# A change to a kernel

A Trainium2 kernel in raw Bass. Each change is traced through the code before it is run; then its result is given, and at the end why.

## The inputs

From the reference program:

~~~python
kernel_name = 'mk_metaformer_d1_conv_nhwc128_d1a0ff'
_drawn_inputs = setup_inputs
def setup_inputs(seed: int = 0):
    np.random.seed(seed)
    _w = jnp.asarray
    def _rec_inputs():
        import jax
        import jax.numpy as jnp
        _gk = jax.random.key(seed)
        x = -0.0002091 + 1 * jax.random.normal(jax.random.fold_in(_gk, 1), (16, 112, 112, 128), jnp.float32)
        return x
    x = _rec_inputs()
    def _L0_conv_setup():
        import jax, jax.numpy as jnp
        import numpy as np
        WS = 7
        NH = 8
        C = 128
        HS = C // NH
        def _rel_index(ws):
            coords = np.stack(np.meshgrid(np.arange(ws), np.arange(ws), indexing='ij'), 0).reshape(2, -1)
            rel = coords[:, :, None] - coords[:, None, :] + (ws - 1)
            return jnp.asarray(rel[0] * (2 * ws - 1) + rel[1])
        key = jax.random.key(seed)
        ks = jax.random.split(key, 6)
        B, H, W = (16, 112, 112)
        s = 0.02
        return {'x': jax.random.normal(ks[0], (B, H, W, C), jnp.float32), 'w_q': jax.random.normal(ks[1], (C, C), jnp.float32) * s, 'w_k': jax.random.normal(ks[2], (C, C), jnp.float32) * s, 'w_v': jax.random.normal(ks[3], (C, C), jnp.float32) * s, 'w_o': jax.random.normal(ks[4], (C, C), jnp.float32) * s, 'b_o': jnp.zeros((C,), jnp.float32), 'rel_bias': jax.random.normal(ks[5], ((2 * WS - 1) ** 2, NH), jnp.float32) * s}
    _L0_conv_all = _L0_conv_setup()
    _L0_conv_in = {k: v for k, v in _L0_conv_all.items() if k in ('w_q', 'w_k', 'w_v', 'w_o', 'b_o', 'rel_bias', )}
    del _L0_conv_all
    def _L0_ffn_setup():
        import jax, jax.numpy as jnp
        import numpy as np
        BN_EPS = 1e-05
        key = jax.random.key(seed)
        k1, k2, k3 = jax.random.split(key, 3)
        B, T, I, H = (64, 2048, 128, 128)
        x = jax.random.normal(k1, (B, T, I), dtype=jnp.float32)
        W = jax.random.normal(k2, (H, I), dtype=jnp.float32) * (1.0 / np.sqrt(I))
        V = jnp.linalg.qr(jax.random.normal(k3, (H, H), dtype=jnp.float32))[0]
        gamma = jnp.ones((H,), dtype=jnp.float32)
        beta = jnp.zeros((H,), dtype=jnp.float32)
        return {'x': x, 'W': W, 'V': V, 'gamma': gamma, 'beta': beta}
    _L0_ffn_all = _L0_ffn_setup()
    _L0_ffn_in = {k: v for k, v in _L0_ffn_all.items() if k in ('W', 'V', 'gamma', 'beta', )}
    del _L0_ffn_all
    return {
        "x": x,
        "L0_conv_w_q": _L0_conv_in["w_q"],
        "L0_conv_w_k": _L0_conv_in["w_k"],
        "L0_conv_w_v": _L0_conv_in["w_v"],
        "L0_conv_w_o": _L0_conv_in["w_o"],
        "L0_conv_b_o": _L0_conv_in["b_o"],
        "L0_conv_rel_bias": _L0_conv_in["rel_bias"],
        "L0_ffn_W": _L0_ffn_in["W"],
        "L0_ffn_V": _L0_ffn_in["V"],
        "L0_ffn_gamma": _L0_ffn_in["gamma"],
        "L0_ffn_beta": _L0_ffn_in["beta"],
    }
def setup_inputs(seed=0):
    import zlib
    import numpy as np
    out = dict(_drawn_inputs(seed))
    spreads = {'L0_conv_b_o': (0.0, 0.1), 'L0_ffn_gamma': (1.0, 0.556), 'L0_ffn_beta': (0.0, 0.414)}
    factors = {'L0_conv_w_q': 8.0,
     'L0_conv_w_k': 8.0,
     'L0_conv_w_v': 8.0,
     'L0_conv_w_o': 8.0,
     'L0_conv_rel_bias': 8.0}
    for name, (base, spread) in spreads.items():
        noise = np.random.default_rng([zlib.crc32(name.encode()), seed]).standard_normal(out[name].shape)
        drawn = base * np.exp(spread * noise) if base else spread * noise
        out[name] = jnp.asarray(drawn.astype(out[name].dtype))
    for name, factor in factors.items():
        out[name] = (out[name] * factor).astype(out[name].dtype)
    return out
~~~

## The kernel

This version passes the check below. Parts that the changes do not touch are left out, as marked.

~~~python
from contextlib import ExitStack
import concourse.bass as bass
from concourse import mybir
F32 = mybir.dt.float32
BF16 = mybir.dt.bfloat16
I32 = mybir.dt.int32
ALU = mybir.AluOpType
ACT = mybir.ActivationFunctionType
AX_X = mybir.AxisListType.X
C = 128
NH, HS = 8, 16
WS = 7
N = WS * WS
NW = 16
PW = WS * NW
ST = NW * N
HP = NH // 2
SIDE = 2 * WS - 1
RUN = (WS - 1) * SIDE + WS
QR = 64 + N
N2 = 2 * N
HN = NH * N
GP = 2
WB = 2 * GP
DS = NW // (2 * GP)
SPC = ST // 14
VROW = NW * HP * 2 * HS * 2 // 2
REC = 2 * C
HALF = ST // 2
CS = 4
NG = 4
WARM = 16
LN1_EPS, LN2_EPS, BN_EPS = 1e-6, 1e-5, 1e-5
SAME = 1e-6
TINY = 1e-20
TILES = [(0, 4), (4, 7)]
SHARED = [("xT", 0, 1, 0, 0), ("xT", 1, 1, 0, 0), ("u", 0, -3, 0, 1), ("u", 1, -3, 0, 1),
          ("k", 0, 1, 1, 0), ("k", 1, 1, 1, 0), ("o", 0, -2, 1, 1), ("o", 1, -2, 1, 1),
          ("v", 0, 1, 2, 0), ("v", 1, 1, 2, 1),
          ("q", 0, 1, 3, 0), ("q", 1, 1, 3, 0), ("x2T", 0, -2, 3, 1), ("x2T", 1, -2, 3, 1)]
def at_strip(dram, strip):
    return dram[bass.ds(strip, 1)].rearrange("s p t c -> (s p) t c")
def at_least(eng, semaphore, value):
    if not (isinstance(value, int) and value <= 0):
        eng.wait_ge(semaphore, value)
def nth(half, par, ahead=0):
    return half + (par + ahead) // 2 + 1
def build(nc, images, x, w_q, w_k, w_v, w_o, b_o, rel_bias, ffn_w, ffn_wT, ffn_vT, gamma, beta, ident, x1_rec, out):
    NS = x.shape[0]
    with ExitStack() as ctx:
        def sb(name, shape, dt=F32):
            return ctx.enter_context(nc.sbuf_tensor(name, shape, dt))
        identity = sb("identity", [128, 128])
        minus_half = sb("minus_half", [128, 2, WS])
        acc1 = sb("acc1", [PW, WS, C])
        acc2 = sb("acc2", [PW, WS, C])
        phase_a(nc, NS, x, w_q, w_k, w_v, w_o, b_o, rel_bias, ffn_wT, ident, x1_rec, identity, minus_half, acc1, acc2)
        phase_b(nc, NS, 2 * NS // images, x1_rec, ffn_vT, gamma, beta, out, identity, minus_half, acc1, acc2)
def phase_a(nc, NS, x, w_q, w_k, w_v, w_o, b_o, rel_bias, ffn_wT, ident, x1_rec, identity, minus_half, acc1, acc2):
    with ExitStack() as ctx:
        def sb(name, shape, dt=F32):
            return ctx.enter_context(nc.sbuf_tensor(name, shape, dt))
        def sem(name):
            return ctx.enter_context(nc.semaphore(name))
# ... lines 65 to 72 left out
        bo = sb("bo", [PW, C])
# ... lines 74 to 76 left out
        rec = [sb(f"rec{i}", [PW, WS, REC]) for i in range(2)]
# ... lines 78 to 80 left out
        tok_var = sb("tok_var", [PW, 2, WS])
        rs = sb("rs", [PW, 2, WS])
        xn = sb("xn", [PW, WS, C])
        usq = sb("usq", [PW, WS, C])
        xT = sb("xT", [C, NW, N])
# ... lines 86 to 88 left out
        va = [sb(f"va{i}", [N2, 2, NW // 2, HP, 2, HS]) for i in range(2)]
        ones2 = sb("ones2", [N2, 2 * HS])
        ou = [sb(f"ou{i}", [C, ST]) for i in range(2)]
        den = [sb(f"den{i}", [C, ST]) for i in range(2)]
        dsp = sb("dsp", [NH * ST // SPC, SPC])
        rsp = sb("rsp", [NH * ST // SPC, SPC])
        rrow = sb("rrow", [NH, ST])
        rden = sb("rden", [C, ST])
        oT = sb("oT", [C, N, NW])
        x2T = sb("x2T", [C, ST])
        lg = [sb(f"lg{i}", [QR, HP, GP, N2]) for i in range(4)]
        mx = [sb(f"mx{i}", [QR, NH * GP]) for i in range(2)]
        pT = [sb(f"pT{i}", [N2, GP * HP * N2]) for i in range(2)]
        s_bank = ctx.enter_context(nc.psum_tensor("s_bank", [128, HP, 512], F32))
        p_bank = ctx.enter_context(nc.psum_tensor("p_bank", [128, GP, 512], F32))
        h_bank = [ctx.enter_context(nc.psum_tensor(f"h_bank{i}", [128, 512], F32)) for i in range(2)]
# ... lines 105 to 109 left out
        x_kept = [sem("x_kept0"), sem("x_kept1")]
        bo_added = sem("bo_added")
        va_in = [sem("va_in0"), sem("va_in1")]
        rec_out = [sem("rec_out0"), sem("rec_out1")]
        psum = {k: sem(f"{k}_psum") for k in ("xT", "k", "v", "q", "o", "x2T", "u", "D")}
        evac = {k: sem(f"{k}_evac") for k in ("xT", "k", "v", "q", "o", "x2T", "u", "av", "D")}
# ... lines 116 to 122 left out
        spread_in = sem("spread_in")
        rsp_ready = sem("rsp_ready")
        row_in = sem("row_in")
        rden_in = sem("rden_in")
# ... lines 127 to 130 left out
        var_ready = sem("var_ready")
        rs_ready = sem("rs_ready")
        xn_ready = sem("xn_ready")
# ... lines 134 to 136 left out
        def exists(strip):
            return (not isinstance(strip, int)) or 0 <= strip < NS
        def wait_bank(eng, s, use):
            u, back = use, s
            while True:
# ... lines 142 to 148 left out
                if exists(back + rel):
                    eng.wait_ge(evac[what], 2 * (back + rel) + part + 1)
                    return
        def bodies(eng, body):
            for s in range(-3, 4):
                body(s // 2, s % 2)
            with eng.Fori(2, NS // 2 - 2) as half:
                body(half, 0)
                body(half, 1)
            for s in range(NS - 4, NS + 4):
                body(s // 2, s % 2)
        block = ctx.enter_context(nc.Block())
        @block.sync
        def _(sp):
            for dst, src in ((w_in["q"], w_q), (w_in["k"], w_k), (w_in["v"], w_v), (w_in["u"], ffn_wT), (wo, w_o),
                             (identity, ident)):
                sp.dma_start(dst[:, :], src).then_inc(consts, 16)
            sp.dma_start(bo[:, :], bass.AP(b_o.tensor, b_o.offset, [[0, PW], [1, C]])).then_inc(consts, 16)
            sp.wait_ge(setup, NSETUP)
            for i in range(2):
                for t in range(WS):
                    src = bass.AP(rel_bias.tensor, rel_bias.offset + SIDE * t, [[1, WS], [SIDE ** 2, NH], [1, RUN]])
                    sp.dma_start(bias_runs[64 * i + WS * t:64 * i + WS * t + WS, :, 0:RUN], src).then_inc(consts, 16)
            sp.dma_start(xs[0][:, :, :], at_strip(x, 0)).then_inc(x_in[0], 16)
            def body(half, par):
                s = 2 * half + par
                if exists(s - 3):
                    sp.wait_ge(evac["u"], 2 * (s - 2))
                    sp.dma_start(at_strip(x1_rec, s - 3), rec[1 - par][:, :, :]).then_inc(rec_out[1 - par], 16)
                if exists(s + 4):
                    at_least(sp, xn_ready, s + 3)
                    sp.dma_start(xs[par][:, :, :], at_strip(x, s + 4)).then_inc(x_in[par], 16)
                if exists(s - 1):
                    sp.wait_ge(evac["D"], DS * s)
                    sp.dma_start(dsp[:, :],
                                 den[1 - par][0:C:HS, :].rearrange("h (k e) -> h k e", e=SPC)).then_inc(spread_in, 16)
                    if exists(s - 3):
                        sp.wait_ge(rec_out[1 - par], 16 * nth(half, par, -3))
                    sp.dma_start(rec[1 - par][:, :, 0:C], at_strip(x, s - 1)).then_inc(x_kept[1 - par], 16)
                    sp.wait_ge(rsp_ready, s)
                    sp.dma_start(rrow[:, :].rearrange("h (k e) -> h k e", e=SPC),
                                 rsp[:, :]).then_inc(row_in, 16)
                    sp.wait_ge(row_in, 16 * s)
                    sp.dma_start(rden[:, :],
                                 rrow[:, None, :].to_broadcast([NH, HS, ST])).then_inc(rden_in, 16)
                if exists(s + 1):
                    sp.wait_ge(evac["v"], 2 * (s + 2))
                    for h in range(2):
                        for i in range(2):
                            sp.dma_start(va[1 - par][h * N:h * N + N, i, :, :, :, :],
                                         vv[i * N:i * N + N, h, :, :, :, :]).then_inc(va_in[1 - par], 16)
            bodies(sp, body)
            for i in range(2):
                sp.wait_ge(rec_out[i], 16 * (NS // 2))
        @block.gpsimd
        def _(pool):
            nc.gpsimd.memset(bias_runs[:, :, :], 0.0).then_inc(setup, 1)
            nc.gpsimd.memset(minus_half[:, :, :], -0.5).then_inc(setup, 1)
            nc.gpsimd.memset(eps[:, 0, :], C * LN1_EPS).then_inc(setup, 1)
            nc.gpsimd.memset(eps[:, 1, :], C * LN2_EPS).then_inc(setup, 1)
            nc.gpsimd.memset(vv[:, :, :, :, :, :], 0.0).then_inc(setup, 1)
            nc.gpsimd.memset(bn[:, :, :, :], 1.0).then_inc(setup, 1)
            nc.gpsimd.memset(acc1[:, :, :], 0.0).then_inc(setup, 1)
            nc.gpsimd.memset(acc2[:, :, :], 0.0).then_inc(setup, 1)
            nc.gpsimd.memset(ones2[:, 0:HS], 0.0).then_inc(setup, 1)
            nc.gpsimd.memset(ones2[:, HS:2 * HS], 1.0).then_inc(setup, 1)
            pool.wait_ge(setup, NSETUP - 2)
            nc.gpsimd.memset(ones2[0:N, 0:HS], 1.0).then_inc(setup, 1)
            nc.gpsimd.memset(ones2[0:N, HS:2 * HS], 0.0).then_inc(setup, 1)
            pool.wait_ge(setup, NSETUP)
            def body(half, par):
                s = 2 * half + par
                for d in range(DS):
                    if d == 0 and exists(s - 2):
                        pool.wait_ge(rden_in, 16 * (s - 1))
                        pool.wait_ge(evac["av"], DS * (s - 1))
                        at_least(pool, psum["o"], 2 * (s - 2))
                        nc.gpsimd.tensor_tensor(oT[:, :, :].rearrange("c n w -> c w n"),
                                                ou[par][:, :].rearrange("c (w n) -> c w n", n=N),
                                                rden[:, :].rearrange("c (w n) -> c w n", n=N),
                                                ALU.mult).then_inc(oT_ready, 1)
                    if d == 1 and exists(s - 4):
                        pool.wait_ge(usq_ready, s - 3)
                        at_least(pool, acc2_done, s - 4)
                        nc.gpsimd.tensor_tensor(acc2[:, :, :], acc2[:, :, :], usq[:, :, :],
                                                ALU.add).then_inc(acc2_done, 1)
                    if d == 2 and exists(s - 3):
                        pool.wait_ge(evac["u"], 2 * (s - 2))
                        at_least(pool, acc1_done, s - 3)
                        nc.gpsimd.tensor_tensor(acc1[:, :, :], acc1[:, :, :], rec[1 - par][:, :, C:REC],
                                                ALU.add).then_inc(acc1_done, 1)
                    if d == 3 and (exists(s + 3) or exists(s - 2)):
                        pool.wait_ge(var_ready, s + 4)
                        at_least(pool, xn_ready, min(s + 3, NS) if isinstance(s, int) else s + 3)
                        at_least(pool, evac["u"], 2 * (s - 2))
                        nc.gpsimd.tensor_tensor(rs[:, :, :], tok_var[:, :, :], minus_half[0:PW, :, :],
                                                ALU.pow).then_inc(rs_ready, 1)
                    if exists(s):
                        pool.wait_ge(max_ready, DS * s + d + 1)
                        lv = lg[d][:, :, :, :].rearrange("p j g (h m) -> p (j g h) m", m=N)
                        nc.gpsimd.tensor_tensor(lv, lv, mx[d % 2][:, :, None].to_broadcast([QR, NH * GP, N]),
                                                ALU.subtract).then_inc(shifted, 1)
            bodies(pool, body)
        @block.tensor
        def _(pe):
            pe.wait_ge(consts, 16 * NCONST)
            pe.wait_ge(setup, NSETUP)
            pe.wait_ge(made, 2)
            for k, w in enumerate("qkvu"):
# ... lines 258 to 260 left out
            def shared(s, par, use):
# ... lines 262 to 268 left out
                if what == "xT":
                    pe.wait_ge(xn_ready, strip + 1)
                    for t in range(lo, hi):
                        mm = nc.tensor.transpose(dst[:, (t - lo) * PW:(t - lo + 1) * PW], xn[:, t, :],
                                                 identity[0:PW, 0:PW])
                elif what in ("q", "k"):
                    if what == "k":
                        pe.wait_ge(evac["xT"], 2 * (strip + 1))
                    mm = nc.tensor.matmul(dst[:, 0:ST // 2], (wq if what == "q" else wk)[:, :],
                                          xT[:, part * NW // 2:(part + 1) * NW // 2, :], start=True, stop=True)
# ... lines 279 to 285 left out
                    for t in range(lo, hi):
                        mm = nc.tensor.matmul(dst[0:PW, (t - lo) * C:(t - lo + 1) * C],
                                              oT[:, t * WS:(t + 1) * WS, :], wo[:, :], start=True, stop=True)
                elif what == "x2T":
                    pe.wait_ge(evac["o"], 2 * strip + part + 1)
                    for t in range(lo, hi):
                        mm = nc.tensor.transpose(dst[:, (t - lo) * PW:(t - lo + 1) * PW], rec[par][:, t, 0:C],
                                                 identity[0:PW, 0:PW])
                else:
                    pe.wait_ge(evac["x2T"], 2 * strip + part + 1)
                    for t in range(lo, hi):
                        mm = nc.tensor.matmul(dst[0:PW, (t - lo) * C:(t - lo + 1) * C], x2T[:, t * PW:(t + 1) * PW],
                                              wu[:, :], start=True, stop=True)
                mm.then_inc(psum[what], 1)
            def body(half, par):
                s = 2 * half + par
                for d in range(DS):
                    late = s if d >= 2 else s - 1
                    b = DS * s + d - 2
                    if exists(late):
                        pe.wait_ge(shifted, b + 1)
                        for g in range(GP):
                            at_least(pe, evac["D" if g else "av"], b)
                            for j in range(HP):
                                mm = nc.tensor.transpose(p_bank[0:N2, g, 128 * j:128 * j + QR],
                                                         lg[(d - 2) % 4][:, j, g, :], identity[0:QR, 0:QR])
                        mm.then_inc(t_psum, 1)
                    for use in range(len(SHARED)):
                        if SHARED[use][3:] == (d, 0):
                            shared(s, par, use)
                    if exists(s):
                        if d == 0:
                            pe.wait_ge(evac["q"], 2 * (s + 1))
                            pe.wait_ge(evac["k"], 2 * (s + 1))
                        at_least(pe, biased, DS * s + d)
                        for g in range(GP):
                            for i in range(2):
                                w = WB * d + 2 * g + i
                                for j in range(HP):
                                    mm = nc.tensor.matmul(s_bank[64 * i:64 * i + N, j, N2 * g:N2 * g + N2],
                                                          qT[par][32 * j:32 * j + 32, N * w:N * w + N],
                                                          kB[par][32 * j:32 * j + 32, w, :, :], start=True, stop=True,
                                                          skip_group_check=True, tile_position=(32 * j, 64 * i))
                        mm.then_inc(s_psum, 1)
                    if exists(late):
                        pe.wait_ge(p_ready, b + 1)
                        if d == 2:
                            pe.wait_ge(va_in[par], 16 * 4 * nth(half, par))
                        vals = va[par if d >= 2 else 1 - par]
                        for w in range(WB):
                            for j in range(HP):
                                col = ((w // 2 * HP + j) * 2 + w % 2) * N
                                mm = nc.tensor.matmul(p_bank[32 * j:32 * j + 32, 0, N * w:N * w + N],
                                                      vals[:, w % 2, GP * ((d - 2) % 4) + w // 2, j, :, :],
                                                      pT[d % 2][:, col:col + N], start=True, stop=True,
                                                      skip_group_check=True, tile_position=(0, 32 * j))
                        mm.then_inc(av_psum, 1)
                        for j in range(HP):
                            mm = nc.tensor.matmul(p_bank[32 * j:32 * j + 32, 1, 0:WB * N], ones2[:, :],
                                                  pT[d % 2][:, :].rearrange("p (g j e) -> p g j e", g=GP, j=HP)[:, :, j, :],
                                                  start=True, stop=True, skip_group_check=True,
                                                  tile_position=(0, 32 * j))
                        mm.then_inc(psum["D"], 1)
                    for use in range(len(SHARED)):
                        if SHARED[use][3:] == (d, 1):
                            shared(s, par, use)
            bodies(pe, body)
        @block.scalar
        def _(act):
            def read_shared(half, par, use):
                s = 2 * half + par
                what, part, rel, d, _ = SHARED[use]
                strip = s + rel
                if what in ("o", "u") or not exists(strip):
                    return
                src = h_bank[use % 2]
                act.wait_ge(psum[what], 2 * strip + part + 1)
                lo, hi = TILES[part % 2]
                cols = slice(part * (ST // 2), (part + 1) * (ST // 2))
                if what == "xT":
                    if part == 0:
                        at_least(act, psum["q"], 2 * strip)
                    ins = nc.scalar.activation(xT[:, :, lo * WS:hi * WS],
                                               src[:, 0:(hi - lo) * PW].rearrange("p (n w) -> p w n", w=NW), ACT.Copy)
                elif what == "q":
                    if part == 0:
                        at_least(act, s_psum, DS * (strip - 1))
                    ins = nc.scalar.activation(qT[1 - par][:, cols], src[:, 0:ST // 2], ACT.Copy,
                                               scale=float(HS) ** -0.5)
                elif what == "k":
                    if part == 0:
                        at_least(act, s_psum, DS * (strip - 1))
                    for h in range(2):
                        ins = nc.scalar.activation(kB[1 - par][:, part * NW // 2:(part + 1) * NW // 2, h, :],
                                                   src[:, 0:ST // 2].rearrange("p (w n) -> p w n", n=N), ACT.Copy,
                                                   scale=mask[:, h:h + 1])
                elif what == "v":
                    if part == 0:
                        if exists(strip - 1):
                            act.wait_ge(va_in[par], 16 * 4 * nth(half, par))
                        at_least(act, av_psum, DS * (strip - 1))
                    places = [[VROW, N2], [VROW // 2 + HS, 2], [2 * HS, NW], [1, HS]]
                    ins = nc.scalar.activation(
                        bass.AP(vv, part * VROW // 4, places),
                        src[0:N2, :].rearrange("p (h e d) -> p h e d", h=2, d=HS), ACT.Copy)
                else:
                    if part == 0:
                        at_least(act, psum["u"], 2 * strip)
                    ins = nc.scalar.activation(x2T[:, lo * PW:hi * PW], src[:, 0:(hi - lo) * PW], ACT.Copy)
                ins.then_inc(evac[what], 1)
            def body(half, par):
                s = 2 * half + par
                for d in range(DS):
                    late = s if d >= 2 else s - 1
                    b = DS * s + d - 2
                    if exists(late):
                        act.wait_ge(t_psum, b + 1)
                        at_least(act, psum["D"], b - 1)
                        nc.scalar.activation(pT[d % 2][:, :].rearrange("p (w n) -> p w n", n=N),
                                             p_bank[0:N2, :, :].rearrange("p g (w n) -> p (g w) n", n=64)[:, :, 0:N],
                                             ACT.Exp).then_inc(p_ready, 1)
                    for use in range(len(SHARED)):
                        if SHARED[use][3:] == (d, 0):
                            read_shared(half, par, use)
                    if exists(late):
                        batch_cols = slice(WB * N * ((d - 2) % 4), WB * N * ((d - 2) % 4 + 1))
                        act.wait_ge(av_psum, b + 1)
                        if d == 2:
                            at_least(act, oT_ready, s - 1)
                        nc.scalar.activation(ou[par if d >= 2 else 1 - par][:, batch_cols], p_bank[:, 0, 0:WB * N],
                                             ACT.Copy).then_inc(evac["av"], 1)
                        act.wait_ge(psum["D"], b + 1)
                        if d == 2:
                            at_least(act, spread_in, 16 * (s - 1))
                        nc.scalar.activation(den[par if d >= 2 else 1 - par][:, batch_cols], p_bank[:, 1, 0:WB * N],
                                             ACT.Copy).then_inc(evac["D"], 1)
                    if d == 0 and exists(s + 2):
                        act.wait_ge(rs_ready, s + 3)
                        at_least(act, psum["xT"], 2 * (s + 2))
                        for t in range(WS):
                            ins = nc.scalar.activation(xn[:, t, :], xs[par][:, t, :], ACT.Copy, scale=rs[:, 0, t:t + 1])
                        ins.then_inc(xn_ready, 1)
                    if d == 2 and exists(s - 3):
                        act.wait_ge(evac["u"], 2 * (s - 2))
                        at_least(act, acc2_done, s - 3)
                        nc.scalar.activation(usq[:, :, :], rec[1 - par][:, :, C:REC], ACT.Square).then_inc(usq_ready, 1)
                    for use in range(len(SHARED)):
                        if SHARED[use][3:] == (d, 1):
                            read_shared(half, par, use)
            act.wait_ge(setup, NSETUP)
            act.wait_ge(made, NMADE)
            bodies(act, body)
        @block.vector
        def _(dve):
            dve.wait_ge(consts, 16 * NCONST)
            root = float(C) ** 0.5
            nc.vector.tensor_scalar(center[:, :], identity[:, :], -1.0 / C, root, ALU.add, ALU.mult).then_inc(made, 1)
            nc.vector.memset(s_bank[:, :, :], 0.0).then_inc(made, 1)
            nc.vector.tensor_copy(bias[:, :, :].rearrange("p j (h t r) -> p (j h) t r", h=2, t=WS),
# ... lines 445 to 453 left out
            nc.vector.tensor_copy(wv[:, :].rearrange("c (h j d) -> c h j d", h=2, d=HS),
                                  h_bank[0][:, C:2 * C].rearrange("c (h d j) -> c h j d", h=2, d=HS)).then_inc(made, 1)
            nc.vector.tensor_copy(wu[:, :], h_bank[1][:, C:2 * C]).then_inc(made, 1)
            def ln1(half, par, lo, hi):
                if not exists(2 * half + par + 3):
                    return
                if lo == 0:
                    dve.wait_ge(x_in[1 - par], 16 * nth(half, par, 3))
                for t in range(lo, hi):
                    ins = nc.vector.bn_stats(bn[:, 0, t, :], xs[1 - par][:, t, :])
                if hi == WS:
                    ins.then_inc(bn1_ready, 1)
            def ln2(s, par):
                if not exists(s - 2):
                    return
                dve.wait_ge(evac["o"], 2 * (s - 1))
                for t in range(WS):
                    ins = nc.vector.bn_stats(bn[:, 1, t, :], rec[par][:, t, 0:C])
                ins.then_inc(bn2_ready, 1)
            def statistics(s):
                if not (exists(s + 3) or exists(s - 2)):
                    return
                if exists(s + 3):
                    dve.wait_ge(bn1_ready, s + 4)
                if exists(s - 2):
                    dve.wait_ge(bn2_ready, s - 1)
                done = 4 * (s + 3)
                TT = nc.vector.tensor_tensor
                halves = bn[:, :, :, :].rearrange("p l t (h k) -> p l t h k", h=2)
                TT(st[0][:, :, :], halves[:, :, :, 0, 1], halves[:, :, :, 1, 1], ALU.subtract).then_inc(st_steps, 1)
                TT(st[1][:, :, :], halves[:, :, :, 0, 2], halves[:, :, :, 1, 2], ALU.add).then_inc(st_steps, 1)
                dve.wait_ge(st_steps, done + 1)
                nc.vector.scalar_tensor_tensor(st[2][:, :, :], st[0][:, :, :], C / 4.0, st[0][:, :, :], ALU.mult,
                                               ALU.mult).then_inc(st_steps, 1)
                dve.wait_ge(st_steps, done + 2)
                TT(st[3][:, :, :], st[1][:, :, :], eps[:, :, :], ALU.add).then_inc(st_steps, 1)
                dve.wait_ge(st_steps, done + 4)
                at_least(dve, rs_ready, s + 3)
                TT(tok_var[:, :, :], st[2][:, :, :], st[3][:, :, :], ALU.add).then_inc(var_ready, 1)
            def read_shared(half, par, use):
                s = 2 * half + par
                what, part, rel, d, _ = SHARED[use]
                strip = s + rel
                if what not in ("o", "u") or not exists(strip):
                    return
                lo, hi = TILES[part]
                src = h_bank[use % 2][0:PW, 0:(hi - lo) * C].rearrange("p (t c) -> p t c", c=C)
                dve.wait_ge(psum[what], 2 * strip + part + 1)
                if what == "o":
                    if part == 0:
                        dve.wait_ge(bo_added, strip + 1)
                    nc.vector.tensor_tensor(rec[par][:, lo:hi, 0:C], src, rec[par][:, lo:hi, 0:C],
                                            ALU.add).then_inc(evac["o"], 1)
                else:
                    if part == 0:
                        dve.wait_ge(rs_ready, s + 3)
                        at_least(dve, acc1_done, strip - 1)
                        at_least(dve, usq_ready, strip - 1)
                    nc.vector.tensor_tensor(rec[1 - par][:, lo:hi, C:REC], src,
                                            rs[:, 1, lo:hi, None].to_broadcast([PW, hi - lo, C]),
                                            ALU.mult).then_inc(evac["u"], 1)
            def body(half, par):
                s = 2 * half + par
                for d in range(DS):
                    b = DS * s + d
                    if d == 0 and exists(s - 2):
                        dve.wait_ge(x_kept[par], 16 * nth(half, par, -2))
                        nc.vector.tensor_tensor(rec[par][:, :, 0:C], rec[par][:, :, 0:C],
                                                bo[:, None, :].to_broadcast([PW, WS, C]), ALU.add).then_inc(bo_added, 1)
                    if d == 3 and exists(s - 1):
                        dve.wait_ge(spread_in, 16 * s)
                        at_least(dve, row_in, 16 * (s - 1))
                        at_least(dve, rden_in, 16 * (s - 1))
                        at_least(dve, oT_ready, s - 1)
                        nc.vector.reciprocal(rsp[:, :], dsp[:, :]).then_inc(rsp_ready, 1)
                    if exists(s):
                        dve.wait_ge(s_psum, b + 1)
                        at_least(dve, t_psum, b - 3)
                        nc.vector.tensor_tensor(lg[d][:, :, :, :],
                                                s_bank[0:QR, :, 0:GP * N2].rearrange("p j (g e) -> p j g e", g=GP),
                                                bias[:, :, None, :].to_broadcast([QR, HP, GP, N2]),
                                                ALU.add).then_inc(biased, 1)
                        dve.wait_ge(biased, b + 1)
                        at_least(dve, shifted, b - 1)
                        nc.vector.tensor_reduce(mx[d % 2][:, :],
                                                lg[d][:, :, :, :].rearrange("p j g (h m) -> p (j g h) m", m=N),
                                                AX_X, ALU.max).then_inc(max_ready, 1)
                    if d == 0:
                        ln1(half, par, 0, 3)
                    if d == 1:
                        ln1(half, par, 3, WS)
                    if d == 2:
                        ln2(s, par)
                        statistics(s)
                    for use in range(len(SHARED)):
                        if SHARED[use][3:] == (d, 1):
                            read_shared(half, par, use)
            bodies(dve, body)
NCONST = 7 + 2 * WS
NSETUP = 12
NMADE = 9
def phase_b(nc, NS, SEGS, x1_rec, ffn_vT, gamma, beta, out, identity, minus_half, acc1, acc2):
    COLS = 128 * NG
    HALVES = 2
    HC = COLS // HALVES
    CHUNKS = HALF // CS
    WCH = WARM // CS
    TOKENS = float(NS * ST)
    recs = x1_rec.rearrange("s p t c -> (s p t) c").rearrange("(g p u) c -> p g u c", g=NG, u=HALF)
    outs = out.rearrange("(g p u) c -> p g u c", g=NG, u=HALF)
    with ExitStack() as ctx:
        def sb(name, shape, dt=F32):
            return ctx.enter_context(nc.sbuf_tensor(name, shape, dt))
        def sem(name):
            return ctx.enter_context(nc.semaphore(name))
# ... lines 569 to 599 left out
        bank = [ctx.enter_context(nc.psum_tensor(f"bbank{i}", [128, 512], F32)) for i in range(8)]
# ... lines 601 to 620 left out
            def __init__(self, p):
                self.warm = p is None
                self.p = p
                self.n = WCH if self.warm else CHUNKS
                self.offset = CHUNKS - WCH if self.warm else 0
                self.base = 0 if self.warm else WCH + CHUNKS * p
                self.tail_base = 0 if self.warm else CHUNKS * p
            def loads(self, b, q):
                if self.warm:
                    return 1
                return self.p * ((CHUNKS - b + 3) // 4) + 2 + whole(q, b, 4)
            def stores(self, par, q):
                return self.p * (CHUNKS // 2) + 1 + whole(q, par, 2)
        def whole(q, rest, by):
            return (q - rest) // by if isinstance(q, int) else q4[0] * (4 // by) + (q4[1] + q[1] - rest) // by
        q4 = [None, 0]
        def bodies(eng, ps, body):
            first, last = 4, 4 * ((ps.n - 3) // 4)
            if ps.warm or last - first < 8:
                for q in range(-1, ps.n + 1):
                    body(ps, q, q % 4)
                return
            for q in range(-1, first):
                body(ps, q, q % 4)
            with eng.Fori(first // 4, last // 4) as i:
                for k in range(4):
                    q4[:] = [i, k]
                    body(ps, 4 * i + k, k)
            for q in range(last, ps.n + 1):
                body(ps, q, q % 4)
# ... lines 651 to 662 left out
        def has(ps, q):
            return (not isinstance(q, int)) or 0 <= q < ps.n
        def after(q, d):
            return q + d if isinstance(q, int) else ("after", d)
        block = ctx.enter_context(nc.Block())
        @block.sync
        def _(sp):
            for dst, src in ((vT, ffn_vT), (g_col, gamma), (b_col, beta)):
                sp.dma_start(dst[:, :], src).then_inc(par_in, 16)
            def body(ps, q, k4):
                first = isinstance(q, int) and q == -1
                if has(ps, q + 2) or first:
                    for d in ((1, 2) if first else (2,)):
                        b = (k4 + d) % 4
                        starts = isinstance(q, int) and q + d < 4
                        if ps.warm or (isinstance(ps.p, int) and starts):
                            at_least(sp, z_psum, HALVES * CS * (ps.base + (0 if starts else q + d - 3)))
                        else:
                            sp.wait_ge(yo_ready, CS * (ps.tail_base + (0 if starts else q + d - 3)))
                        sp.dma_start(xr[b][:, :, :, :],
                                     recs[:, :, bass.ds(CS * (ps.offset + q + d), CS), :]).then_inc(x_in[b], 16)
                if has(ps, q - 1) and not ps.warm:
                    par = (k4 - 1) % 2
                    sp.wait_ge(yo_ready, CS * (ps.tail_base + q))
                    sp.dma_start(outs[:, :, bass.ds(CS * (q - 1), CS), :], yo[par][:, :, :, :]).then_inc(out_done[par], 16)
            def one_pass(ps):
                bodies(sp, ps, body)
                if not ps.warm:
                    for par in range(2):
                        sp.wait_ge(out_done[par], 16 * (ps.p + 1) * (CHUNKS // 2))
                        sp.sem_inc(pass_written, 1)
            passes(sp, one_pass)
        @block.tensor
        def _(pe):
            pe.wait_ge(prep, 1)
            for k, acc in enumerate((acc1, acc2)):
                for t in range(WS):
                    mm = nc.tensor.matmul(p_bank[k][:, 0:1], acc[:, t, :], ones_col[:, :], start=(t == 0), stop=(t == WS - 1))
                mm.then_inc(prep_psum, 1)
            pe.wait_ge(par_in, 16 * 3)
            nc.tensor.transpose(yT_bank[0][:, 0:C], vT[:, :], identity[:, :]).then_inc(prep_psum, 1)
            pe.wait_ge(prep, 16)
            nc.tensor.transpose(yT_bank[1][:, 0:C], v_a[:, :], identity[:, :]).then_inc(prep_psum, 1)
            pe.wait_ge(prep, 17)
            def turn_in(k4, k, h):
                for i in range(2):
                    nc.tensor.matmul(z_bank[h][k % 2][:, 128 * i:128 * i + 128], xr[k4][:, 2 * h + i, k, C:REC],
                                     identity[:, :], is_transpose=True, start=(i == 0), stop=False, skip_group_check=True)
            def body(ps, q, k4):
                par = k4 % 2
                for k in range(CS):
                    step = CS * (ps.base + q) + k
                    if k == CS - 1 and has(ps, q + 1):
                        b = (k4 + 1) % 4
                        pe.wait_ge(x_in[b], 16 * ps.loads(b, after(q, 1)))
                    for h in range(HALVES):
                        if has(ps, q):
                            if isinstance(q, int) and q == 0 and k == 0 and h == 0:
                                pe.wait_ge(start_ready, 1 if ps.warm else ps.p + 2)
                            at_least(pe, y_ready, HALVES * step + h - 1)
                            nc.tensor.matmul(z_bank[h][k % 2][:, 0:HC], v_aT[:, :],
                                             y[:, (par * CS + k - 1) % (2 * CS), HC * h:HC * h + HC],
                                             start=False, stop=True, skip_group_check=True).then_inc(z_psum, 1)
                        if k < CS - 1 and has(ps, q):
                            turn_in(k4, k + 1, h)
                        if k == CS - 1 and has(ps, q + 1):
                            turn_in((k4 + 1) % 4, 0, h)
                    if not ps.warm and has(ps, q if k else q - 1):
                        done = CS * (ps.tail_base + q) + k
                        use = (k - 1) % 2
                        at_least(pe, yo_ready, done - 2)
                        if k == 0:
                            pe.wait_ge(y_ready, HALVES * step)
                        for g in range(NG):
                            mm = nc.tensor.transpose(yT_bank[use][:, 128 * g:128 * g + 128],
                                                     y[:, (par * CS + k - 1) % (2 * CS), 128 * g:128 * g + 128],
                                                     identity[:, :])
                        mm.then_inc(yT_psum, 1)
            def one_pass(ps):
                bodies(pe, ps, body)
                if not ps.warm:
                    pe.wait_ge(dmax_ready, ps.p + 1)
                    nc.tensor.transpose(p_bank[0][0:1, 0:128], dmax[:, :], identity[:, :]).then_inc(dmax_psum, 1)
            passes(pe, one_pass)
        @block.scalar
        def _(act):
            def body(ps, q, k4):
                par = k4 % 2
                if not has(ps, q):
                    return
                for k in range(CS):
                    for h in range(HALVES):
                        idx = (CS * (ps.base + q) + k) * HALVES + h
                        act.wait_ge(z_psum, idx + 1)
                        nc.scalar.activation(y[:, par * CS + k, HC * h:HC * h + HC], z_bank[h][k % 2][:, 0:HC],
                                             ACT.Sigmoid, bias=c_col[:, :], scale=a_col[:, :]).then_inc(y_ready, 1)
            def one_pass(ps):
                bodies(act, ps, body)
            act.wait_ge(prep, 17)
            passes(act, one_pass)
        @block.gpsimd
        def _(pool):
            pool.wait_ge(prep, 6)
            nc.gpsimd.tensor_scalar(w_ve[:, :], var[:, :], BN_EPS, None, ALU.add).then_inc(w_ve_ready, 1)
            pool.wait_ge(w_ve_ready, 1)
            nc.gpsimd.tensor_tensor(w_rs[:, :], w_ve[:, :], minus_half[:, 0, 0:1], ALU.pow).then_inc(prep, 1)
# ... lines 769 to 805 left out
            def body(ps, q, k4):
                if ps.warm:
                    return
                for k in range(CS):
                    if not has(ps, q if k else q - 1):
                        continue
                    before = q if k else after(q, -1)
                    chunk = k4 if k else (k4 - 1) % 4
                    done = CS * (ps.tail_base + q) + k
                    use = (k - 1) % 2
                    dve.wait_ge(yT_psum, done)
                    if k == 1 and not (isinstance(q, int) and q < 2 and isinstance(ps.p, int) and ps.p == 0):
                        stores = ps.stores(chunk % 2, before if isinstance(before, int) else after(q, 0)) - 1
                        dve.wait_ge(out_done[chunk % 2], 16 * stores)
                    nc.vector.tensor_tensor(yo[chunk % 2][:, :, (k - 1) % CS, :],
                                            yT_bank[use][:, :].rearrange("p (g c) -> p g c", c=C),
                                            xr[chunk][:, :, (k - 1) % CS, 0:C], ALU.add).then_inc(yo_ready, 1)
# ... lines 823 to 849 left out
def kernel(**inputs):
# ... lines 851 to 854 left out
    B, H, W, _ = x.shape
    NS = B * H * W // ST
# ... lines 857 to 869 left out
    args = [nc.dram_tensor(k, v.shape, mybir.dt.from_np(v.dtype), kind="ExternalInput").ap() for k, v in arrays.items()]
    x1_rec = nc.dram_tensor("x1_rec", (NS, PW, WS, REC), F32, kind="Internal").ap()
    out = nc.dram_tensor("out", (NS * ST, C), F32, kind="ExternalOutput").ap()
# ... lines 873 to 876 left out
~~~

## The check

Each version is built for the chip and then run in the instruction-level simulator with its race detector on. The run must end, and the outputs must be finite and agree with the reference within bounds. A version can fail by a data race, a semaphore race, a deadlock, NaN or inf, wrong values, a read of memory that it has not written, or a refusal by the build. The simulator fills memory that was never written with NaN and refuses most reads of bytes that still belong to an earlier tile. The race detector takes semaphore waits and drains, with what follows from them, as order. Queue order serves between TensorE's matmuls and transposes, except in the row-tile case below; on another engine it does not order a compute instruction's write after an earlier compute instruction's read, whatever the distance. It also counts as data races, when nothing orders them, two engines on one PSUM bank and 32-partition quadrant, reads included; two matmuls from different row tiles of one tiling mode into one bank and quadrant; and two Pool instructions in which different Q7 cores both read or both write the same 16 partitions, the cores being counted from each operand's start partition. A wait on an engine's compute instruction covers its earlier compute instructions. Most reads of SBUF or PSUM bytes last written under another tensor's name are refused, padding included.

## Change 1, to the kernel above

~~~diff
--- before.py
+++ after.py
@@ -34,10 +34,10 @@
 SAME = 1e-6
 TINY = 1e-20
 TILES = [(0, 4), (4, 7)]
-SHARED = [("xT", 0, 1, 0, 0), ("xT", 1, 1, 0, 0), ("u", 0, -3, 0, 1), ("u", 1, -3, 0, 1),
-          ("k", 0, 1, 1, 0), ("k", 1, 1, 1, 0), ("o", 0, -2, 1, 1), ("o", 1, -2, 1, 1),
-          ("v", 0, 1, 2, 0), ("v", 1, 1, 2, 1),
-          ("q", 0, 1, 3, 0), ("q", 1, 1, 3, 0), ("x2T", 0, -2, 3, 1), ("x2T", 1, -2, 3, 1)]
+SHARED = [("xT", 0, 1, 0, 0), ("xT", 1, 1, 0, 0), ("x2T", 0, -3, 0, 1), ("x2T", 1, -3, 0, 1),
+          ("k", 0, 1, 1, 0), ("k", 1, 1, 1, 0), ("u", 0, -3, 1, 1), ("u", 1, -3, 1, 1),
+          ("v", 0, 1, 2, 0), ("o", 0, -2, 2, 1), ("o", 1, -2, 2, 1),
+          ("q", 0, 1, 3, 0), ("q", 1, 1, 3, 0), ("v", 1, 1, 3, 1)]
 def at_strip(dram, strip):
     return dram[bass.ds(strip, 1)].rearrange("s p t c -> (s p) t c")
 def at_least(eng, semaphore, value):
@@ -92,7 +92,7 @@
         den = [sb(f"den{i}", [C, ST]) for i in range(2)]
         dsp = sb("dsp", [NH * ST // SPC, SPC])
         rsp = sb("rsp", [NH * ST // SPC, SPC])
-        rrow = sb("rrow", [NH, ST])
+        rows = nc.dram_tensor("rden_rows", (NH, ST), F32, kind="Internal").ap()
         rden = sb("rden", [C, ST])
         oT = sb("oT", [C, N, NW])
         x2T = sb("x2T", [C, ST])
@@ -172,25 +172,25 @@
             sp.dma_start(xs[0][:, :, :], at_strip(x, 0)).then_inc(x_in[0], 16)
             def body(half, par):
                 s = 2 * half + par
+                if exists(s - 1):
+                    sp.wait_ge(evac["D"], DS * s)
+                    sp.dma_start(dsp[:, :], den[1 - par][0:C:HS, :].rearrange("h (k e) -> h k e", e=SPC))\
+                        .then_inc(spread_in, 16)
                 if exists(s - 3):
                     sp.wait_ge(evac["u"], 2 * (s - 2))
                     sp.dma_start(at_strip(x1_rec, s - 3), rec[1 - par][:, :, :]).then_inc(rec_out[1 - par], 16)
+                if exists(s - 1):
+                    sp.wait_ge(rsp_ready, s)
+                    sp.dma_start(rows.rearrange("h (k e) -> (h k) e", e=SPC), rsp[:, :]).then_inc(row_in, 16)
+                    sp.wait_ge(row_in, 16 * s)
+                    sp.dma_start(rden[:, :], bass.AP(rows.tensor, rows.offset, [[ST, NH], [0, HS], [1, ST]]))\
+                        .then_inc(rden_in, 16)
+                    if exists(s - 3):
+                        sp.wait_ge(rec_out[1 - par], 16 * nth(half, par, -3))
+                    sp.dma_start(rec[1 - par][:, :, 0:C], at_strip(x, s - 1)).then_inc(x_kept[1 - par], 16)
                 if exists(s + 4):
                     at_least(sp, xn_ready, s + 3)
                     sp.dma_start(xs[par][:, :, :], at_strip(x, s + 4)).then_inc(x_in[par], 16)
-                if exists(s - 1):
-                    sp.wait_ge(evac["D"], DS * s)
-                    sp.dma_start(dsp[:, :],
-                                 den[1 - par][0:C:HS, :].rearrange("h (k e) -> h k e", e=SPC)).then_inc(spread_in, 16)
-                    if exists(s - 3):
-                        sp.wait_ge(rec_out[1 - par], 16 * nth(half, par, -3))
-                    sp.dma_start(rec[1 - par][:, :, 0:C], at_strip(x, s - 1)).then_inc(x_kept[1 - par], 16)
-                    sp.wait_ge(rsp_ready, s)
-                    sp.dma_start(rrow[:, :].rearrange("h (k e) -> h k e", e=SPC),
-                                 rsp[:, :]).then_inc(row_in, 16)
-                    sp.wait_ge(row_in, 16 * s)
-                    sp.dma_start(rden[:, :],
-                                 rrow[:, None, :].to_broadcast([NH, HS, ST])).then_inc(rden_in, 16)
                 if exists(s + 1):
                     sp.wait_ge(evac["v"], 2 * (s + 2))
                     for h in range(2):
@@ -219,7 +219,7 @@
             def body(half, par):
                 s = 2 * half + par
                 for d in range(DS):
-                    if d == 0 and exists(s - 2):
+                    if d == 1 and exists(s - 2):
                         pool.wait_ge(rden_in, 16 * (s - 1))
                         pool.wait_ge(evac["av"], DS * (s - 1))
                         at_least(pool, psum["o"], 2 * (s - 2))
@@ -227,27 +227,27 @@
                                                 ou[par][:, :].rearrange("c (w n) -> c w n", n=N),
                                                 rden[:, :].rearrange("c (w n) -> c w n", n=N),
                                                 ALU.mult).then_inc(oT_ready, 1)
-                    if d == 1 and exists(s - 4):
+                    if d == 2 and exists(s - 4):
                         pool.wait_ge(usq_ready, s - 3)
                         at_least(pool, acc2_done, s - 4)
                         nc.gpsimd.tensor_tensor(acc2[:, :, :], acc2[:, :, :], usq[:, :, :],
                                                 ALU.add).then_inc(acc2_done, 1)
-                    if d == 2 and exists(s - 3):
+                    if d == 3 and exists(s - 3):
                         pool.wait_ge(evac["u"], 2 * (s - 2))
                         at_least(pool, acc1_done, s - 3)
                         nc.gpsimd.tensor_tensor(acc1[:, :, :], acc1[:, :, :], rec[1 - par][:, :, C:REC],
                                                 ALU.add).then_inc(acc1_done, 1)
-                    if d == 3 and (exists(s + 3) or exists(s - 2)):
-                        pool.wait_ge(var_ready, s + 4)
-                        at_least(pool, xn_ready, min(s + 3, NS) if isinstance(s, int) else s + 3)
-                        at_least(pool, evac["u"], 2 * (s - 2))
-                        nc.gpsimd.tensor_tensor(rs[:, :, :], tok_var[:, :, :], minus_half[0:PW, :, :],
-                                                ALU.pow).then_inc(rs_ready, 1)
                     if exists(s):
                         pool.wait_ge(max_ready, DS * s + d + 1)
                         lv = lg[d][:, :, :, :].rearrange("p j g (h m) -> p (j g h) m", m=N)
                         nc.gpsimd.tensor_tensor(lv, lv, mx[d % 2][:, :, None].to_broadcast([QR, NH * GP, N]),
                                                 ALU.subtract).then_inc(shifted, 1)
+                    if d == 0 and (exists(s + 2) or exists(s - 3)):
+                        pool.wait_ge(var_ready, s + 3)
+                        at_least(pool, xn_ready, min(s + 2, NS) if isinstance(s, int) else s + 2)
+                        at_least(pool, evac["u"], 2 * (s - 3))
+                        nc.gpsimd.tensor_tensor(rs[:, :, :], tok_var[:, :, :], minus_half[0:PW, :, :],
+                                                ALU.pow).then_inc(rs_ready, 1)
             bodies(pool, body)
         @block.tensor
         def _(pe):
@@ -419,19 +419,19 @@
                             at_least(act, spread_in, 16 * (s - 1))
                         nc.scalar.activation(den[par if d >= 2 else 1 - par][:, batch_cols], p_bank[:, 1, 0:WB * N],
                                              ACT.Copy).then_inc(evac["D"], 1)
-                    if d == 0 and exists(s + 2):
+                    if d == 2 and exists(s + 2):
                         act.wait_ge(rs_ready, s + 3)
                         at_least(act, psum["xT"], 2 * (s + 2))
                         for t in range(WS):
                             ins = nc.scalar.activation(xn[:, t, :], xs[par][:, t, :], ACT.Copy, scale=rs[:, 0, t:t + 1])
                         ins.then_inc(xn_ready, 1)
-                    if d == 2 and exists(s - 3):
+                    for use in range(len(SHARED)):
+                        if SHARED[use][3:] == (d, 1):
+                            read_shared(half, par, use)
+                    if d == 3 and exists(s - 3):
                         act.wait_ge(evac["u"], 2 * (s - 2))
                         at_least(act, acc2_done, s - 3)
                         nc.scalar.activation(usq[:, :, :], rec[1 - par][:, :, C:REC], ACT.Square).then_inc(usq_ready, 1)
-                    for use in range(len(SHARED)):
-                        if SHARED[use][3:] == (d, 1):
-                            read_shared(half, par, use)
             act.wait_ge(setup, NSETUP)
             act.wait_ge(made, NMADE)
             bodies(act, body)
@@ -516,10 +516,6 @@
                 s = 2 * half + par
                 for d in range(DS):
                     b = DS * s + d
-                    if d == 0 and exists(s - 2):
-                        dve.wait_ge(x_kept[par], 16 * nth(half, par, -2))
-                        nc.vector.tensor_tensor(rec[par][:, :, 0:C], rec[par][:, :, 0:C],
-                                                bo[:, None, :].to_broadcast([PW, WS, C]), ALU.add).then_inc(bo_added, 1)
                     if d == 3 and exists(s - 1):
                         dve.wait_ge(spread_in, 16 * s)
                         at_least(dve, row_in, 16 * (s - 1))
@@ -538,16 +534,20 @@
                         nc.vector.tensor_reduce(mx[d % 2][:, :],
                                                 lg[d][:, :, :, :].rearrange("p j g (h m) -> p (j g h) m", m=N),
                                                 AX_X, ALU.max).then_inc(max_ready, 1)
-                    if d == 0:
-                        ln1(half, par, 0, 3)
-                    if d == 1:
-                        ln1(half, par, 3, WS)
-                    if d == 2:
-                        ln2(s, par)
-                        statistics(s)
+                    if d == 0 and exists(s - 2):
+                        dve.wait_ge(x_kept[par], 16 * nth(half, par, -2))
+                        nc.vector.tensor_tensor(rec[par][:, :, 0:C], rec[par][:, :, 0:C],
+                                                bo[:, None, :].to_broadcast([PW, WS, C]), ALU.add).then_inc(bo_added, 1)
                     for use in range(len(SHARED)):
                         if SHARED[use][3:] == (d, 1):
                             read_shared(half, par, use)
+                    if d == 1:
+                        ln1(half, par, 0, 3)
+                    if d == 2:
+                        ln1(half, par, 3, WS)
+                    if d == 3:
+                        ln2(s, par)
+                        statistics(s)
             bodies(dve, body)
 NCONST = 7 + 2 * WS
 NSETUP = 12
~~~

### Trace

1. The diff, hunk by hunk.
 - `SHARED`: `x2T` goes from rel -2 at (3,1) to rel -3 at (0,1). `u` goes to (1,1), `o` to (2,1), `v` part 1 to (3,1). This affects `h_bank[use % 2]`.
 - `rrow` in SBUF becomes DRAM `rden_rows`.
 - `block.sync` body: spread first, then the record store, rows, `rden`, the kept x, and the `xs` prefetch.
 - Pool: `oT` moves to d 1, `acc2` to d 2, `acc1` to d 3, and `rs` to the end of d 0 with counts one lower.
 - Scalar: `xn` moves to d 2, and `usq` to d 3 after the shared reads.
 - Vector: the `bo` add moves after the max; `ln1` moves to d 1 and 2; `ln2` and `statistics` move to d 3, after the shared reads.

2. Bank alternation. The new uses 0 to 13 are xT0, xT1, x2T0, x2T1, k0, k1, u0, u1, v0, o0, o1, q0, q1, v1. There are still fourteen, so the parity carries over to the next body. v0 is on bank 0, o0 on 1, o1 on 0, q0 on 1, q1 on 0 and v1 on 1. Producer and consumer both index `use % 2`. List order agrees with (d, stage) order. `wait_bank` is partly left out; its printed end uses `evac[what]` at `2 * (back + rel) + part + 1`, which takes the new rel from the table.

3. DRAM rows. SPC = 784/56... more exactly ST/14 = 784/14 = 56, so `rsp` is [112, 56]. `rows` viewed as `(h k) e` is [112, 56], and the read pattern [[784, 8],[0, 16],[1, 784]] gives 128 rows of 784 for `rden`. A repeated source is legal. The read waits `row_in` 16·s. The next write waits `rsp_ready`, whose reciprocal waited `rden_in` 16·(s-1), so the previous read is over. The row bytes are written before they are read, and this closes.

4. Is `rden` overwritten under the Pool multiply? `rsp_ready` s comes after `at_least(dve, oT_ready, s - 1)`. Pool's body s at d 1 gives the (s-1)th `oT_ready` for strip s-2, and it waits `rden_in` 16·(s-1) from the previous sync body. No cycle forms. Scalar's overwrite of `ou[par]` at d 2 waits `oT_ready` s-1. Closed by that line.

5. The `rs` counts. The first Pool instance is s = -2 (`exists(0)`), giving count 1 = s+3. `statistics` first runs at s = -3 and gives `var_ready` 1 = s+4; Pool at s = -2 waits s+3 = 1. A middle trip, s = 10: Pool waits `var_ready` 13, made in body 9 from `ln1` strip 12 and `ln2` strip 7. `xn` strip 12 waits `rs_ready` 13, and `u` strip 7 at d 1 also waits 13. At the end, s = NS+2, the wait is NS+5, and `statistics(NS+1)` supplies NS+5. `tok_var` is rewritten in body s after `rs_ready` s+3. These counts agree.

6. Sync order and deadlock. In body s the spread needs `evac["D"]` 4s, reached at d 1. The store needs `evac["u"]` 2(s-2), reached at d 1. `rsp_ready` s is at Vector d 3, which needs the spread. `u` at d 1 needs `x2T` at d 0 and `rs` at d 0; neither needs later sync work of body s. The `xs` prefetch waits `xn_ready` s+3, from Scalar d 2, and its data is first used in body s+1. `va_in` for strip s+1 needs v1 at d 3 of body s, and TensorE uses it in body s+1 at d 2. No cycle appears.

7. Accumulator feeds. `usq` at Scalar d 3 waits `acc2_done` s-3, made by Pool at d 2, which waits `usq_ready` s-3 from body s-1. Pool's `acc1` at d 3 reads strip s-3 in `rec[1 - par]`, whose parity is right. `u` waits `acc1_done` s-4 and `usq_ready` s-4, covering strip s-5 in that buffer. This pair is ordered.

8. Every `rec` index for 0:C against its strip. The kept x of strip s-1 goes to `rec[1 - par]`: right. The `bo` add for strip s-2 uses `rec[par]`: right. `o` for s-2 uses `rec[par]`: right. `ln2` for s-2 uses `rec[par]`: right. `x2T` is now strip s-3, which lives in `rec[1 - par]`. Its printed line is still `nc.tensor.transpose(dst[...], rec[par][:, t, 0:C], ...)`, called as `shared(s, par, use)`. Does anything re-aim `par`? Some lines at the head of `shared` are left out; no printed line rebinds it, and the diff does not touch them.

9. Run with s = 3, par = 1. `x2T` is for strip 0, held in `rec[0]`. The transpose reads `rec[1][:, t, 0:C]`, where strip 1 is being assembled. Its gate is `evac["o"]` at 2·0+part+1 = 1 or 2, produced for strip 0 in body 2. The writers of `rec[1]` columns 0:C nearby are the sync DMA of strip 1, issued at the end of body 2's `exists(s - 1)` block with `x_kept[1]`, and Vector's `bo` add at d 0 of body 3.

10. Does some wait order them? At d 0 TensorE waits `shifted` and `p_ready` for strip 2's last batches, the `q` and `k` evacuations, `biased` 12 (= 4·3+0) and a bank wait on `evac`. `biased` 12 is Vector's last logits add of body 2, before the `bo` add of body 3. Nothing printed waits for `x_kept` or `bo_added` of strip 1, and the `bo` add does not wait on `psum["x2T"]`. So a TensorE read and a Vector write of `rec[1]` are unordered, and the DMA write is unordered too.

11. Middle trip, s = 10: the transpose reads `rec[0]` (strip 8) for strip 7, with the same missing order against the `bo` add of strip 8. Even on a benign schedule the FFN would take x of strip s-2 in place of x1 of strip s-3, while `rs` and the kept x1 belong to strip s-3. Wrong numbers would follow. At s = 3 the first kept DMA into `rec[1]` may not have landed, so NaN could also be read.

12. Weighing. Steps 3 to 7 close on named waits. Step 8 leaves `rec[par]` against a rel of -3. The unordered pair exists on every schedule and is met first at s = 3; the unwritten read depends on timing, and the wrong values come only at the comparison. The forecast is a data race on `rec`, between the `x2T` transposes and the `bo` add or kept-x DMA. The unseen head of `shared` is the remaining doubt.

Verdict before the run: it fails with a data race (chance of passing: 8 in 100).

### Result

The version failed with a data race.

~~~text
RaceCondition: Single-core race (core 0)
READ(rec1) without proper synchronization with prior op WRITE(rec1) that updates x_kept1 to 16, but this READ only waited on x_kept1 >= 0. The prior op is SDMA packets on HWDGE queue of SP (qSPDynamicHW) engines 0,1,2,3,4,5,6,7,8,9,10,11,12,13,14,15 (#46 on engine 0).
Prior Instruction I-112 :  SP DMACopy out=[dt.float32@rec1_set:[[1792, 112], [256, 7], [1, 128]]] in=[dt.float32@in_x_set+100352:[[128, 784], [1, 1], [1, 128]]] queue=qSPDynamicHW mode=Copy oob_is_err=True cce_op=AluOpType.bypass single_packet=False ant_dge_precooked=False  update:S[x_kept1]+=16
Current Instruction I-1354 :  PE Matmult wait:S[o_evac]>=1 out=[dt.float32@h_bank0_set:[[512, 128], [1, 112]]] in=[dt.float32@identity_set:[[128, 112], [1, 112]], dt.float32@rec1_set:[[1792, 112], [1, 128]]] start_tensor_calc=True stop_tensor_calc=True is_transpose=True tile_size=(128, 128) tile_position=(0, 0) 
~~~

## Trying a fix

Steps 8 to 10 found it: the message's PE Matmult, waiting only `o_evac` >= 1, reads `rec1` at s = 3, while SP's copy of strip 1 raises `x_kept1` to 16. The `x2T` source must name the buffer of strip s-3, `rec[1 - par]`; an added wait would still leave wrong data.

~~~diff
--- before.py
+++ after.py
@@ -290,5 +290,5 @@
                     pe.wait_ge(evac["o"], 2 * strip + part + 1)
                     for t in range(lo, hi):
-                        mm = nc.tensor.transpose(dst[:, (t - lo) * PW:(t - lo + 1) * PW], rec[par][:, t, 0:C],
+                        mm = nc.tensor.transpose(dst[:, (t - lo) * PW:(t - lo + 1) * PW], rec[1 - par][:, t, 0:C],
                                                  identity[0:PW, 0:PW])
                 else:
~~~

The existing `evac["o"]` wait now covers the buffer read. The next kept x there waits `rec_out`, whose store waits `evac["u"]`, which follows these transposes. For the moved `v` part 1, the next `psum["xT"]` wait covers its reads of `xT` by TensorE order. No count or space changes. The left-out heads of `shared` and `wait_bank` are the remaining risk; a pass is likely. Chance of passing: 90 in 100.

The patched version passed the check.

The pass agrees with this: with `rec[1 - par]` as the source, the waits already in the code order the transposes after strip s-3's writes and ahead of the next load, and the outputs agree with the reference; the patched version was not run on a chip. The patch cures the fault and adds no wait, gives up no overlap and no part of the change. The change's other hunks passed only together, so none is proven alone.

## Why change 1 failed

DMA data may be read behind a wait that covers its full semaphore count, and a lower count of that semaphore does not show that it has landed; the message applies that rule, and the Trainium skill's DMA page agrees. Such a wait may also be implied by a chain of other waits, but the `evac["o"]` wait for strip 0 implies nothing about the copy of strip 1. Before the change, rel -2 made `rec[par]` the right buffer, and the chain `x_kept`, `bo_added`, `evac["o"]` covered the same strip. A chip would be harmed too: by the code, even a lucky order feeds the FFN strip s-2.

The trace in hindsight. Steps 8 to 10 decided it. The message names the kept-x DMA, one of the two writers listed in step 12. Step 10 is off in one detail: "`shifted` and `p_ready` for strip 2's last batches". At s = 3, d = 0, b = 10 and both waits are for 11, which covers strip 2 up to its third batch; its last is b = 11. The cause is unaffected. Steps 2 and 8 leaned on left-out lines of `wait_bank` and `shared`; the failing run settles that nothing there re-aimed `par` for this read. The failing run stopped at the race, so it showed neither the wrong strip nor the possible NaN of step 11; both come from the same index, and the patched version has neither.

To carry over. When a pipelined use is moved to another relative strip, recompute the parity of every double-buffer index in its body, and check that its semaphore wait vouches for the buffer actually read.
